# Group-norm statistics: one-pass second normalisation around the first pass's means, with the PE group sums and DVE arithmetic rewritten to match

A Trainium2 kernel in raw Bass, reviewed for correctness before it was run.

## The reference

~~~python
import numpy as np
import jax
import jax.numpy as jnp
def _softmax(x, axis=-1):
    return jax.nn.softmax(x, axis=axis)
def _gelu(x):
    return jax.nn.gelu(x, approximate=True)
def _silu(x):
    return jax.nn.silu(x)
def _sigmoid(x):
    return jax.nn.sigmoid(x)
def _layernorm(x, axis=-1, eps=1e-05):
    m = jnp.mean(x, axis=axis, keepdims=True)
    v = jnp.var(x, axis=axis, keepdims=True)
    return (x - m) / jnp.sqrt(v + eps)
def _scatter_add(tgt, idx, src, axis=0):
    return tgt.at[idx].add(src)
def _segment_sum(src, seg, n):
    return jax.ops.segment_sum(src, seg, n)
kernel_name = 'mk_conv_preact_d2_conv_nchw768_r2_e7c208'
def setup_inputs(seed: int=0):
    np.random.seed(seed)
    _w = jnp.asarray
    def _rec_inputs():
        import jax
        import jax.numpy as jnp
        _gk = jax.random.key(seed)
        x = -4.65e-05 + 0.9999 * jax.random.normal(jax.random.fold_in(_gk, 1), (16, 384, 32, 32), jnp.float32)
        return x
    x = _rec_inputs()
    def _L0_conv_setup():
        import jax, jax.numpy as jnp
        from jax import lax
        import numpy as np
        H = W = 32
        SCALE = 64.0
        STRIDE = 16
        CHAN_PER_POS = 16
        KSIZE = 3
        SIGMA = 0.5
        BATCH = 16
        def _init_offset_grid():
            offs = []
            n = 3
            for ih in range(-n, n + 1):
                for iw in range(-n, n + 1):
                    if ih == 0 and iw == 0:
                        continue
                    offs.append([iw * STRIDE / SCALE, ih * STRIDE / SCALE])
            return np.array(offs, dtype=np.float32)
        def _displace(x, offset):
            B, C, h, w = x.shape
            F_off = offset.shape[0]
            bind = C // F_off
            off_px = offset * SCALE
            off_int = lax.stop_gradient(jnp.round(off_px))
            sub = off_px - off_int
            dx = jnp.repeat(off_int[:, 0].astype(jnp.int32), bind)
            dy = jnp.repeat(off_int[:, 1].astype(jnp.int32), bind)
            iy = jnp.arange(h)[None, :] - dy[:, None]
            ix = jnp.arange(w)[None, :] - dx[:, None]
            vy = (iy >= 0) & (iy < h)
            vx = (ix >= 0) & (ix < w)
            iyc = jnp.clip(iy, 0, h - 1)
            ixc = jnp.clip(ix, 0, w - 1)
            ch = jnp.arange(C)
            shifted = x[:, ch[:, None, None], iyc[:, :, None], ixc[:, None, :]]
            mask = (vy[:, :, None] & vx[:, None, :]).astype(x.dtype)
            shifted = shifted * mask[None]
            r = jnp.arange(KSIZE, dtype=x.dtype) - KSIZE // 2
            fx = r[None, :]
            fy = r[:, None]
            kx = fx[None] + sub[:, 0][:, None, None]
            ky = fy[None] + sub[:, 1][:, None, None]
            kern = jnp.exp(-(kx * kx + ky * ky) / (2.0 * SIGMA * SIGMA))
            kern = kern / kern.sum(axis=(1, 2), keepdims=True)
            kern_c = jnp.repeat(kern, bind, axis=0)
            out = lax.conv_general_dilated(shifted, kern_c[:, None, :, :], window_strides=(1, 1), padding='SAME', feature_group_count=C, dimension_numbers=('NCHW', 'OIHW', 'NCHW'))
            return out
        key = jax.random.key(seed)
        k1, k2 = jax.random.split(key)
        C = 48 * CHAN_PER_POS
        x = jax.random.normal(k1, (BATCH, C, H, W), dtype=jnp.float32)
        offset = jnp.asarray(_init_offset_grid()) + 0.01 * jax.random.normal(k2, (48, 2), dtype=jnp.float32)
        return {'x': x, 'offset': offset}
    _L0_conv_all = _L0_conv_setup()
    _L0_conv_in = {k: v for k, v in _L0_conv_all.items() if k in ('offset',)}
    del _L0_conv_all
    def _L1_conv_setup():
        import math
        import jax, jax.numpy as jnp
        import numpy as np
        DIM = 384
        TARGET_DIM = 512
        def _hadamard_matrix(n: int) -> np.ndarray:
            H = np.array([[1.0]], dtype=np.float32)
            while H.shape[0] < n:
                H = np.block([[H, H], [H, -H]])
            return H / math.sqrt(n)
        _H = jnp.asarray(_hadamard_matrix(TARGET_DIM))
        key = jax.random.key(seed)
        x = jax.random.normal(key, (16, 384, 56, 56), dtype=jnp.float32)
        return {'x': x}
    _L1_conv_all = _L1_conv_setup()
    _L1_conv_in = {k: v for k, v in _L1_conv_all.items() if k in ()}
    del _L1_conv_all
    return {'x': x, 'L0_conv_offset': _L0_conv_in['offset']}
def reference(x, L0_conv_offset):
    import jax
    import jax.numpy as jnp
    def _L0_conv_ref(x, offset):
        import jax, jax.numpy as jnp
        from jax import lax
        import numpy as np
        H = W = 32
        SCALE = 64.0
        STRIDE = 16
        CHAN_PER_POS = 16
        KSIZE = 3
        SIGMA = 0.5
        BATCH = 16
        def _init_offset_grid():
            offs = []
            n = 3
            for ih in range(-n, n + 1):
                for iw in range(-n, n + 1):
                    if ih == 0 and iw == 0:
                        continue
                    offs.append([iw * STRIDE / SCALE, ih * STRIDE / SCALE])
            return np.array(offs, dtype=np.float32)
        def _displace(x, offset):
            B, C, h, w = x.shape
            F_off = offset.shape[0]
            bind = C // F_off
            off_px = offset * SCALE
            off_int = lax.stop_gradient(jnp.round(off_px))
            sub = off_px - off_int
            dx = jnp.repeat(off_int[:, 0].astype(jnp.int32), bind)
            dy = jnp.repeat(off_int[:, 1].astype(jnp.int32), bind)
            iy = jnp.arange(h)[None, :] - dy[:, None]
            ix = jnp.arange(w)[None, :] - dx[:, None]
            vy = (iy >= 0) & (iy < h)
            vx = (ix >= 0) & (ix < w)
            iyc = jnp.clip(iy, 0, h - 1)
            ixc = jnp.clip(ix, 0, w - 1)
            ch = jnp.arange(C)
            shifted = x[:, ch[:, None, None], iyc[:, :, None], ixc[:, None, :]]
            mask = (vy[:, :, None] & vx[:, None, :]).astype(x.dtype)
            shifted = shifted * mask[None]
            r = jnp.arange(KSIZE, dtype=x.dtype) - KSIZE // 2
            fx = r[None, :]
            fy = r[:, None]
            kx = fx[None] + sub[:, 0][:, None, None]
            ky = fy[None] + sub[:, 1][:, None, None]
            kern = jnp.exp(-(kx * kx + ky * ky) / (2.0 * SIGMA * SIGMA))
            kern = kern / kern.sum(axis=(1, 2), keepdims=True)
            kern_c = jnp.repeat(kern, bind, axis=0)
            out = lax.conv_general_dilated(shifted, kern_c[:, None, :, :], window_strides=(1, 1), padding='SAME', feature_group_count=C, dimension_numbers=('NCHW', 'OIHW', 'NCHW'))
            return out
        return _displace(x, offset)
    def _L1_conv_ref(x):
        import math
        import jax, jax.numpy as jnp
        import numpy as np
        DIM = 384
        TARGET_DIM = 512
        def _hadamard_matrix(n: int) -> np.ndarray:
            H = np.array([[1.0]], dtype=np.float32)
            while H.shape[0] < n:
                H = np.block([[H, H], [H, -H]])
            return H / math.sqrt(n)
        _H = jnp.asarray(_hadamard_matrix(TARGET_DIM))
        B, C, Hs, Ws = x.shape
        xr = jnp.transpose(x, (0, 2, 3, 1)).reshape(-1, DIM)
        xp = jnp.pad(xr, ((0, 0), (0, TARGET_DIM - DIM)))
        y = xp @ _H.astype(x.dtype)
        y = y[:, :DIM]
        y = y.reshape(B, Hs, Ws, C)
        return jnp.transpose(y, (0, 3, 1, 2))
    def _gn(v, G=32, eps=1e-05):
        B_, C_, H_, W_ = v.shape
        g = v.reshape(B_, G, C_ // G, H_, W_)
        m = jnp.mean(g, axis=(2, 3, 4), keepdims=True)
        s = jnp.var(g, axis=(2, 3, 4), keepdims=True)
        return ((g - m) / jnp.sqrt(s + eps)).reshape(v.shape)
    def _ln_c(v, eps=1e-06):
        m = jnp.mean(v, axis=1, keepdims=True)
        s = jnp.var(v, axis=1, keepdims=True)
        return (v - m) / jnp.sqrt(s + eps)
    def _ln_t(v, eps=1e-05):
        m = jnp.mean(v, axis=-1, keepdims=True)
        s = jnp.var(v, axis=-1, keepdims=True)
        return (v - m) / jnp.sqrt(s + eps)
    def _to_tokens(v):
        B_, C_, H_, W_ = v.shape
        return v.reshape(B_, C_, H_ * W_).transpose(0, 2, 1)
    def _from_tokens(t, like):
        B_, C_, H_, W_ = like.shape
        return t.transpose(0, 2, 1).reshape(B_, C_, H_, W_)
    x = x + _L0_conv_ref(_gn(x), L0_conv_offset)
    x = x + _L1_conv_ref(_gn(x))
    return x
_drawn_inputs = setup_inputs
def setup_inputs(seed=0):
    import zlib
    import numpy as np
    out = dict(_drawn_inputs(seed))
    spreads = {}
    factors = {}
    for name, (base, spread) in spreads.items():
        noise = np.random.default_rng([zlib.crc32(name.encode()), seed]).standard_normal(out[name].shape)
        drawn = base * np.exp(spread * noise) if base else spread * noise
        out[name] = jnp.asarray(drawn.astype(out[name].dtype))
    for name, factor in factors.items():
        out[name] = (out[name] * factor).astype(out[name].dtype)
    return out
~~~

## The kernel before

This version passed the check below.

Parts that the change does not touch are left out, as marked.

~~~python
import numpy as np
import concourse.bass as bass
from concourse import mybir
from contextlib import ExitStack
FP32 = mybir.dt.float32
FP16 = mybir.dt.float16
INT32 = mybir.dt.int32
ALU = mybir.AluOpType
ACT = mybir.ActivationFunctionType
AX = mybir.AxisListType
BATCH, CHANNELS, HEIGHT, WIDTH = 16, 384, 32, 32
PIXELS = HEIGHT * WIDTH
OFFSETS = 48
BIND = CHANNELS // OFFSETS
PX_SCALE = 64.0
CT = CHANNELS // 128
GROUP = CHANNELS // 32
EPS = 1e-5
TARGET = 512
ROUND = 12582912.0
FAR = 31.5
HALF_SCALE = 256.0
RING = 12
EXTRA = BATCH - RING
DEEP = 3
EARLY = 2
FAST = 9
TAPS_X, TAPS_Y = WIDTH, 6
MORE_LINKS = 33
CHUNKS = 8
LATE_PATCH = {4: (0, 1), 5: (2,), 6: (3,), 7: (4, 5)}
SUM_PAIRS = [(a, b) for a in range(CT) for b in range(CT) if abs(a - b) <= 1]
CLUSTER = 8
CLUSTERS = OFFSETS // CLUSTER
SP_CLUSTERS, ACT_CLUSTERS = (0, 1, 2), (5, 4, 3)
POOL_LOW = range(3, BATCH, 2)
G_IOTA, G_DX, G_DY, G_NEAR = 0, 48, 83, 92
G_ROW = G_NEAR + 44
G_COL = G_ROW + CHUNKS
G_SPAN = G_COL + 1
G_INSIDE = G_SPAN + WIDTH + 2
G_EYE = G_INSIDE + WIDTH + 2
G_SUM = G_EYE + 128
G_END = G_SUM + 128 * len(SUM_PAIRS)
def geometry_constants():
# ... lines 46 to 48 left out
    g[:, G_IOTA:G_IOTA + OFFSETS] = np.arange(OFFSETS)
    g[:, G_DX:G_DX + 32] = xi[:, None] - np.arange(32)[None]
    g[:, G_DX + 32:G_DX + 35] = [-1, 0, 1]
    g[:, G_DY:G_DY + 6] = yi[:, None] - np.arange(6)[None] + 1
    g[:, G_DY + 6:G_DY + 9] = [-1, 0, 1]
    g[:, G_NEAR:G_NEAR + 44] = np.abs(g[:, G_DX:G_DX + 44]) <= 1
    g[:, G_ROW:G_ROW + CHUNKS] = 4 * np.arange(CHUNKS)[None] + yi[:, None]
    g[:, G_COL] = xi
    g[:, G_SPAN:G_INSIDE] = np.arange(-1, WIDTH + 1)
    g[:, G_INSIDE + 1:G_INSIDE + 1 + WIDTH] = 1
    g[:, G_EYE:G_EYE + 128] = np.eye(128)
    for n, (a, b) in enumerate(SUM_PAIRS):
        g[:, G_SUM + 128 * n:G_SUM + 128 * (n + 1)] = (128 * b + p[:, None]) // GROUP == (128 * a + p[None]) // GROUP
    return g
def hadamard_constants():
    h = np.array([[1.0]], np.float32)
    while h.shape[0] < 128:
        h = np.block([[h, h], [h, -h]])
    return np.concatenate([h, -h], axis=1).astype(np.float16)
def place_of(i):
    return (i - EXTRA) % RING
def blocks_in(u):
    return (FAST - u + DEEP - 1) // DEEP
def build(nc, x_pad, offset, geo, had, out):
    ds = bass.ds
    x1_rows = nc.dram_tensor("x1_rows", [CHANNELS, BATCH * PIXELS], FP32).ap()
    stat_rows = nc.dram_tensor("stat_rows", [CHANNELS, BATCH * 2], FP32).ap()
    gn_rows = nc.dram_tensor("gn_rows", [CHANNELS, BATCH * 2], FP32).ap()
# ... lines 77 to 79 left out
    with ctx:
        def sb(name, shape, dt=FP32):
            return ctx.enter_context(nc.sbuf_tensor(name, shape, dt))
        def sem(name):
            return ctx.enter_context(nc.semaphore(name))
        ring = sb("ring", [128, CT, RING, PIXELS])
        blk = sb("blk", [128, 2 * DEEP, PIXELS])
        other_a = sb("other_a", [128, PIXELS])
        parts = sb("parts", [128, 2, 2, CT, PIXELS], FP16)
        geo_sb = sb("geo_sb", [128, G_END])
        had_sb = sb("had_sb", [128, 2, 128], FP16)
        off_sb = sb("off_sb", [128, 2 * OFFSETS])
        rank = sb("rank", [128, OFFSETS])
        scrap = sb("scrap", [128, 4])
        count_f = sb("count_f", [128, 1])
        count_i = sb("count_i", [128, 1], INT32)
        sel = sb("sel", [128, FAST, 5])
        norm = sb("norm", [128, FAST, 2])
        view = sb("view", [128, FAST, CHUNKS + 1])
        place = sb("place", [128, FAST, 3], INT32)
        rows = sb("rows", [128, OFFSETS + CLUSTERS], INT32)
        halfstat = sb("halfstat", [128, 4, CT - 1, 2, 6])
        pivot = sb("pivot", [128, BATCH])
        sums = sb("sums", [128, 2, BATCH])
        stat = sb("stat", [128, CT, BATCH, 2])
        gn = sb("gn", [128, CT, BATCH, 2])
        tmp = sb("tmp", [128, 3, CT, BATCH])
        moment = sb("moment", [128, CT, BATCH])
        blk_gn = sb("blk_gn", [128, FAST, 2])
        blk_half = sb("blk_half", [128, DEEP, 2, 6])
        blk_stat = sb("blk_stat", [128, DEEP, 2])
        early = parts[:, :, :, :, :].rearrange("p a b c d -> p (a b c d)").bitcast(FP32)
        wide = early[:, 0:OFFSETS * OFFSETS]
        flip = early[:, 0:2 * PIXELS].rearrange("p (u j c) -> p u j c", u=2, c=128)
        conv_w = early[:, OFFSETS * OFFSETS:OFFSETS * OFFSETS + FAST * TAPS_Y * TAPS_X]\
            .rearrange("p (k y x) -> p k y x", k=FAST, y=TAPS_Y)
        spare = OFFSETS * OFFSETS + FAST * TAPS_Y * TAPS_X
        px = early[:, spare:spare + 5 * OFFSETS].rearrange("p (v f) -> p v f", v=5)
        spare += 5 * OFFSETS
        wk = early[:, spare:spare + 6 * OFFSETS].rearrange("p (v f) -> p v f", v=6)
        spare += 6 * OFFSETS
        taps = early[:, spare:spare + FAST * 44].rearrange("p (k d) -> p k d", k=FAST)
        spare += FAST * 44
        place_f = early[:, spare:spare + FAST * 3].rearrange("p (k d) -> p k d", k=FAST)
        axes = EARLY * 2
        in_view = wk.rearrange("p v f -> p (v f)")[:, 0:axes * (WIDTH + 2)].rearrange("p (k a c) -> p k a c", k=EARLY, a=2)
        product = wk.rearrange("p v f -> p (v f)")[:, axes * (WIDTH + 2):axes * (2 * WIDTH + 2)]\
            .rearrange("p (k a c) -> p k a c", k=EARLY, a=2)
        tap3 = wk.rearrange("p v f -> p (v f)")[:, axes * (2 * WIDTH + 2):axes * (2 * WIDTH + 5)]\
# ... lines 129 to 131 left out
        ps = [ctx.enter_context(nc.psum_tensor(f"ps{n}", [128, 2, 512], FP32)) for n in range(4)]
# ... lines 133 to 141 left out
        conv_w_done = sem("conv_w_done")
        sum_in = sem("sum_in")
        sum_done = sem("sum_done")
        std_in = sem("std_in")
        std_done = sem("std_done")
        gn_done = sem("gn_done")
        x_in = [sem(f"x_in{u}") for u in range(DEEP)]
        shift_in = [sem(f"shift_in{u}") for u in range(DEEP)]
# ... lines 150 to 186 left out
        block = ctx.enter_context(nc.Block())
        def bc(ap, shape):
            return ap.broadcast_to(shape)
        def first_tile(n):
# ... lines 191 to 196 left out
        def mix_a(eng, n):
            eng.wait_ge(xn_done[0], n + 1)
            eng.wait_ge(xn_done[2], n + 1)
            if n >= 2:
                eng.wait_ge(low_done[0], n - 1)
            eng.tensor_tensor(sum_a(n), first_tile(n), last_tile(n), ALU.add).then_inc(mixed[0], 1)
        def mix_b(eng, n):
            eng.wait_ge(mixed[0], n + 1)
            eng.tensor_tensor(last_tile(n), first_tile(n), last_tile(n), ALU.subtract).then_inc(mixed[1], 1)
        def low(eng, n, s, source):
            eng.wait_ge(high_done[s], n + 1)
            if n >= 2:
                eng.wait_ge(product_done, CT * (n - 1))
            eng.tensor_tensor(parts[:, n % 2, 1, s, :], source, parts[:, n % 2, 0, s, :], ALU.subtract).then_inc(low_done[s], 1)
        def patch(eng, clusters, first, count, signal, ready=None):
            def row_of(n):
                return eng.value_load(rows[0:1, n:n + 1], min_val=0, max_val=CHANNELS - BIND)
# ... lines 214 to 244 left out
        def _(sp):
            sp.dma_start(off_sb[:, :], bc(offset.rearrange("(a f) k -> a (f k)", a=1), [128, 2 * OFFSETS])).then_inc(const_in, 16)
            sp.dma_start(geo_sb[:, :], geo).then_inc(const_in, 16)
            sp.dma_start(had_sb[:, :, :], had.rearrange("p (s n) -> p s n", s=2)).then_inc(const_in, 16)
            def fetch_shifted(k):
# ... lines 250 to 273 left out
            for k in range(DEEP):
                fetch_plain(k)
            sp.wait_ge(gn_done, 1)
            sp.dma_start(gn_rows.rearrange("(t c) n -> c t n", t=CT), gn[:, :, :, :].rearrange("c t b k -> c t (b k)")).then_inc(gn_out, 16)
            sp.wait_ge(gn_out, 16)
            for k in range(EARLY):
# ... lines 280 to 312 left out
            for n in range(BATCH):
# ... lines 314 to 318 left out
                if n in LATE_PATCH:
                    if n == min(LATE_PATCH):
                        with sp.If(active > FAST):
                            sp.wait_ge(reload_done, 16 * EXTRA)
                            patch(sp, range(CLUSTERS), 0, EXTRA, more_patched)
                            sp.wait_ge(more_patched, 16 * 2 * OFFSETS)
                    patch(sp, LATE_PATCH[n], 0, EXTRA, late_patch_done, lambda: sp.wait_ge(reload_done, 16 * EXTRA))
            for u in range(2):
                sp.wait_ge(store_done[u], 16 * (BATCH // 2))
# ... lines 328 to 360 left out
        def _(act):
            act.wait_ge(exp_in, 1)
            act.activation(taps[:, :, :], taps[:, :, :], ACT.Exp, scale=-2.0).then_inc(exp_done, 1)
            for i in range(BATCH):
                act.wait_ge(load_done[i % 4], 16 * (i // 4 + 1))
# ... lines 366 to 371 left out
                act.activation(aside[1], image, ACT.Square,
                               bias=image[:, 0:1], scale=-1.0, accum_out=sums[:, 1, i:i + 1]).then_inc(sum_stat_done, 1)
                k = i - RING
                if 0 <= k < EARLY:
                    act.wait_ge(conv_w_done, 1)
                    act.wait_ge(flipped, k + 1)
                    for j in range(CHUNKS):
                        last = act.activation(flip[:, k, j, :], ps[k][:, j // 4, 128 * (j % 4):128 * (j % 4 + 1)],
                                              ACT.Copy, scale=view[:, k, j:j + 1])
                    last.then_inc(flip_masked, 1)
            act.wait_ge(std_in, 1)
            act.activation(tmp[:, 1, :, :], tmp[:, 1, :, :], ACT.Sqrt).then_inc(std_done, 1)
            def centre(k, u):
                act.wait_ge(shift_in[u], 16 * (k // DEEP + 1))
                act.wait_ge(gn_in[k], 16)
                act.activation(blk[:, DEEP + u, :], blk[:, DEEP + u, :], ACT.Identity,
                               bias=blk_gn[:, k, 0:1], scale=1.0).then_inc(centred, 1)
            act.wait_ge(gn_done, 1)
            act.dma_start(stat_rows.rearrange("(t c) n -> c t n", t=CT), stat[:, :, :, :].rearrange("c t b k -> c t (b k)")).then_inc(stat_out, 16)
            act.wait_ge(gn_out, 16)
            for k in range(EARLY, DEEP + EARLY):
# ... lines 393 to 396 left out
            with act.If(active > FAST):
                with act.Fori(FAST, OFFSETS) as k:
                    m = k - FAST
                    act.wait_ge(more_exp_in, m + 1)
                    act.activation(taps[:, 0:1, :], taps[:, 0:1, :], ACT.Exp, scale=-2.0).then_inc(more_exp_done, 1)
                    act.wait_ge(more_in, 48 * m + 48)
                    act.activation(blk[:, DEEP, :], blk[:, DEEP, :], ACT.Identity,
                                   bias=blk_gn[:, 0, 0:1], scale=1.0).then_inc(more_centred, 1)
            patch_kept(act, ACT_CLUSTERS, active)
            act.wait_ge(std_in, 2)
            act.activation(tmp[:, 1, :, :], tmp[:, 1, :, :], ACT.Sqrt).then_inc(std_done, 1)
            act.wait_ge(gn_done, 2)
            def normalise(n, t, target):
                i = n + EXTRA
                act.activation(target, ring[:, t, place_of(i), :], ACT.Identity,
                               bias=gn[:, t, i % BATCH, 1:2], scale=gn[:, t, i % BATCH, 0:1]).then_inc(xn_done[t], 1)
            def outer_tiles(n):
                if n == RING:
# ... lines 415 to 432 left out
            def high_b(n):
                act.wait_ge(mixed[1], n + 1)
                high(n, 1, last_tile(n))
            def high(n, s, source):
                act.activation(parts[:, n % 2, 0, s, :], source, ACT.Copy).then_inc(high_done[s], 1)
            act.wait_ge(patch_done, 16 * FAST)
            outer_tiles(0)
            middle_tile(0)
            for n in range(BATCH):
                if n == 0:
                    high_a(n)
                if n + 1 < BATCH:
                    outer_tiles(n + 1)
                if n > 0:
                    high_a(n)
                high_b(n)
                if n + 1 < BATCH:
                    middle_tile(n + 1)
        @block.tensor
        def _(pe):
            pe.wait_ge(const_in, 48)
            def group_sums(turn):
                for step in range(2):
                    pe.wait_ge(sum_in, 2 * turn + step + 1)
                    for n, (a, b) in enumerate(SUM_PAIRS):
                        last = pe.matmul(ps[0][:, step, BATCH * a:BATCH * (a + 1)],
                                         geo_sb[:, G_SUM + 128 * n:G_SUM + 128 * (n + 1)],
                                         stat[:, b, :, 0] if step == 0 else moment[:, b, :],
                                         start=(n == 0), stop=(n == len(SUM_PAIRS) - 1))
                    last.then_inc(sum_done, 1)
            eye = geo_sb[:, G_EYE:G_EYE + 128]
            def transpose_block(pixels, shifted):
                for j in range(CHUNKS):
                    last = pe.transpose(pixels[:, j // 4, 128 * (j % 4):128 * (j % 4 + 1)],
                                        shifted[:, 128 * j:128 * (j + 1)], eye)
                return last
            def convolve_block(sums, pixels, weights):
                for bank in range(2):
                    seen = 16 * bank
                    for j in range(3 * bank, 3 * bank + 5):
                        lo = max(4 * j - 1, 16 * bank)
                        hi = min(4 * j + 5, 16 * bank + 16)
                        for a, b in ((lo, seen), (seen, hi)):
                            if a < b:
                                last = pe.matmul(sums[:, bank, 32 * (a - 16 * bank):32 * (b - 16 * bank)],
                                                 pixels[:, j, :], weights[:, a - (4 * j - 1):b - (4 * j - 1), :],
                                                 start=(j == 3 * bank), stop=(j == 3 * bank + 4 and b == hi))
                        seen = hi
                return last
            def transposes(k):
                if k < EARLY:
                    pe.wait_ge(shift_in[k], 16)
                else:
                    pe.wait_ge(centred, k - EARLY + 1)
                if k >= 2:
                    pe.wait_ge(flip_masked, k - 1)
                transpose_block(ps[k % 2], blk[:, DEEP + k % DEEP, :]).then_inc(flipped, 1)
            def convolve(k):
                pe.wait_ge(flip_masked, k + 1)
                if 2 <= k < 2 + EARLY:
                    pe.wait_ge(partial_done, k - 1)
                elif k >= 2:
                    pe.wait_ge(x1_done, k - 1)
                convolve_block(ps[2 + k % 2], flip[:, k % 2], conv_w[:, k]).then_inc(convolved, 1)
            pe.wait_ge(conv_w_done, 1)
            for k in range(EARLY):
                transposes(k)
            for k in range(EARLY):
                convolve(k)
            group_sums(0)
            pe.wait_ge(gn_done, 1)
            transposes(EARLY)
            for k in range(EARLY, FAST):
                if k + 1 < FAST:
                    transposes(k + 1)
                convolve(k)
            pe.wait_ge(rank_done, 1)
            active = pe.value_load(count_i[0:1, 0:1], min_val=0, max_val=OFFSETS)
            with pe.If(active > FAST):
                pe.wait_ge(x1_done, FAST)
                with pe.Fori(FAST, OFFSETS) as k:
                    m = k - FAST
                    pe.wait_ge(more_centred, m + 1)
                    transpose_block(ps[0], blk[:, DEEP, :]).then_inc(more_flipped, 1)
                    pe.wait_ge(more_masked, m + 1)
                    pe.wait_ge(more_conv_w, m + 1)
                    convolve_block(ps[2], flip[:, 1], conv_w[:, 0]).then_inc(more_convolved, 1)
            group_sums(1)
            operands = (((2, 0), (0, 0)), ((2, 1), (0, 0)), ((2, 0), (1, 0)))
            for n in range(BATCH):
                for m in range(CT):
                    if CT * n + m >= 4:
                        pe.wait_ge(result_done, CT * n + m - 3)
                    sums = ps[(CT * n + m) % 4]
                    for at, (s, sign) in enumerate(operands[m]):
                        pe.wait_ge(low_done[s], n + 1)
                        for h in range(2):
                            for part in range(2):
                                last = pe.matmul(sums[:, h, :], had_sb[:, sign, :],
                                                 parts[:, n % 2, part, s, 512 * h:512 * (h + 1)],
                                                 start=(at == 0 and part == 0), stop=(at == 1 and part == 1))
                    last.then_inc(product_done, 1)
        @block.vector
        def _(dve):
            links = [0]
            def link(ins):
                links[0] += 1
                ins.then_inc(dve_link, 1)
                dve.wait_ge(dve_link, links[0])
            dve.wait_ge(const_in, 48)
            iota = geo_sb[:, G_IOTA:G_IOTA + OFFSETS]
            off_v = off_sb[:, :].rearrange("p (f k) -> p k f", k=2)
            o, rnd = wk[:, 0:2, :], px[:, 1:3, :]
            link(dve.tensor_scalar(o, off_v, PX_SCALE, 64.0, ALU.mult, ALU.min))
            link(dve.tensor_scalar(o, o, -64.0, None, ALU.max))
            link(dve.tensor_scalar(wk[:, 2:4, :], o, ROUND, None, ALU.add))
            link(dve.tensor_scalar(rnd, wk[:, 2:4, :], ROUND, None, ALU.subtract))
            link(dve.tensor_tensor(px[:, 3:5, :], o, rnd, ALU.subtract))
            dve.tensor_copy(px[:, 0, :], iota)
            link(dve.tensor_tensor(wk[:, 4:6, :], rnd, rnd, ALU.mult))
            link(dve.tensor_scalar(wk[:, 4:6, :], wk[:, 4:6, :], FAR * FAR, None, ALU.is_lt))
            link(dve.tensor_tensor(wk[:, 0, :], wk[:, 4, :], wk[:, 5, :], ALU.mult))
            link(dve.tensor_reduce(count_f[:, :], wk[:, 0, :], AX.X, ALU.add))
            dve.tensor_copy(count_i[:, :], count_f[:, :])
            link(dve.scalar_tensor_tensor(wk[:, 1, :], wk[:, 0, :], -float(OFFSETS), iota, ALU.mult, ALU.add))
            wide_v = wide.rearrange("p (f g) -> p f g", f=OFFSETS)
            full = [128, OFFSETS, OFFSETS]
            link(dve.tensor_tensor(wide_v, bc(wk[:, 1:2, :], full),
                                   bc(wk[:, 1, :].rearrange("p (f o) -> p f o", o=1), full), ALU.is_lt))
            link(dve.tensor_reduce(rank[:, :], wide_v, AX.X, ALU.add))
            link(dve.tensor_scalar(wk[:, 0, :], rank[:, :], float(BIND), None, ALU.mult))
            link(dve.tensor_reduce(wk[:, 1, 0:CLUSTERS], wk[:, 0, :].rearrange("p (a b) -> p a b", b=CLUSTER), AX.X, ALU.min))
            dve.tensor_copy(rows[:, 0:OFFSETS], wk[:, 0, :])
            dve.tensor_copy(rows[:, OFFSETS:], wk[:, 1, 0:CLUSTERS]).then_inc(rank_done, 1)
            def slot_parameters(slot_ids, n, link, placed, exp_in, exp_done, exp_count, weighed):
                keep = slice(0, n)
                shape = [128, n, OFFSETS]
                hit = wide[:, 0:n * OFFSETS].rearrange("p (k f) -> p k f", k=n)
                pick = wide[:, n * OFFSETS:2 * n * OFFSETS].rearrange("p (k f) -> p k f", k=n)
                rank_v = rank[:, :].rearrange("p (o f) -> p o f", o=1)
                link(dve.tensor_tensor(hit, bc(rank_v, shape), bc(slot_ids, shape), ALU.is_equal))
                for v in range(5):
                    link(dve.tensor_tensor(pick, hit, bc(px[:, v:v + 1, :], shape), ALU.mult))
                    link(dve.tensor_reduce(sel[:, keep, v], pick, AX.X, ALU.add))
                f, dx, dy = sel[:, keep, 0:1], sel[:, keep, 1:2], sel[:, keep, 2:3]
                link(dve.tensor_scalar(place_f[:, keep, 0:1], f, float(BIND), None, ALU.mult))
                link(dve.tensor_scalar(place_f[:, keep, 1:2], f, float(BIND * PIXELS), float(PIXELS), ALU.mult, ALU.add))
                link(dve.scalar_tensor_tensor(place_f[:, keep, 2:3], dy, -float(WIDTH), dx, ALU.mult, ALU.subtract))
                link(dve.tensor_scalar(place_f[:, keep, 2:3], place_f[:, keep, 2:3], 1.0 - PIXELS, PIXELS - 1.0, ALU.max, ALU.min))
# ... lines 582 to 588 left out
                link(dve.tensor_tensor(view[:, keep, 0:CHUNKS], bc(geo_sb[:, G_ROW:G_ROW + CHUNKS].rearrange("p (o d) -> p o d", o=1), [128, n, CHUNKS]),
                                       bc(dy, [128, n, CHUNKS]), ALU.subtract))
                link(dve.tensor_tensor(view[:, keep, CHUNKS:], bc(geo_sb[:, G_COL:G_COL + 1].rearrange("p (o d) -> p o d", o=1), [128, n, 1]),
                                       dx, ALU.subtract))
                link(dve.tensor_scalar(view[:, keep, :], view[:, keep, :], 15.5, None, ALU.subtract))
                link(dve.tensor_tensor(view[:, keep, :], view[:, keep, :], view[:, keep, :], ALU.mult))
                link(dve.tensor_scalar(view[:, keep, :], view[:, keep, :], 256.0, None, ALU.is_lt))
                link(dve.tensor_tensor(view[:, keep, 0:CHUNKS], view[:, keep, 0:CHUNKS], bc(view[:, keep, CHUNKS:], [128, n, CHUNKS]), ALU.mult))
                dve.wait_ge(exp_done, exp_count)
                link(dve.tensor_tensor(taps[:, keep, :], taps[:, keep, :],
                                       bc(geo_sb[:, G_NEAR:G_NEAR + 44].rearrange("p (o d) -> p o d", o=1), [128, n, 44]), ALU.mult))
                link(dve.tensor_reduce(norm[:, keep, 0:1], taps[:, keep, 32:35], AX.X, ALU.add))
                link(dve.tensor_reduce(norm[:, keep, 1:2], taps[:, keep, 41:44], AX.X, ALU.add))
                link(dve.reciprocal(norm[:, keep, :], norm[:, keep, :]))
                link(dve.tensor_tensor(taps[:, keep, 0:32], taps[:, keep, 0:32], bc(norm[:, keep, 0:1], [128, n, 32]), ALU.mult))
                link(dve.tensor_tensor(taps[:, keep, 35:41], taps[:, keep, 35:41], bc(norm[:, keep, 1:2], [128, n, 6]), ALU.mult))
# ... lines 605 to 608 left out
            def slot_ids(k, n):
                return geo_sb[:, ds(G_IOTA + k, n)].rearrange("p (k o) -> p k o", o=1)
            slot_parameters(slot_ids(0, FAST), FAST, link, place_done, exp_in, exp_done, 1, conv_w_done)
            def combine(i):
                dve.wait_ge(stat_done, i + 1)
                for t in range(CT - 1):
                    last = dve.bn_aggr(stat[:, t, i, :], halfstat[:, i % 4, t, :, :].rearrange("p h s -> p (h s)"))
                return last
            for i in range(BATCH):
                dve.wait_ge(load_done[i % 4], 16 * (i // 4 + 1))
                for t in range(CT - 1):
                    for h in range(2):
                        last = dve.bn_stats(halfstat[:, i % 4, t, h, :], ring[:, t, place_of(i), 512 * h:512 * (h + 1)])
                last.then_inc(stat_done, 1)
                if i >= 1:
                    combine(i - 1)
            link(combine(BATCH - 1))
            dve.wait_ge(sum_stat_done, BATCH)
            deviation, second_moment = tmp[:, 1, 0, :], tmp[:, 2, 0, :]
            link(dve.tensor_scalar(deviation, sums[:, 0, :], 1.0 / PIXELS, None, ALU.mult))
            dve.tensor_tensor(stat[:, CT - 1, :, 0], pivot[:, :], deviation, ALU.subtract)
            link(dve.tensor_tensor(second_moment, deviation, deviation, ALU.mult))
            link(dve.scalar_tensor_tensor(stat[:, CT - 1, :, 1], sums[:, 1, :], 1.0 / PIXELS, second_moment, ALU.mult, ALU.subtract))
            def early_shares():
                keep, shape = slice(0, EARLY), [128, EARLY, 2, WIDTH]
                wide_shape = [128, EARLY, 2, WIDTH + 2]
                def const(at):
                    return bc(geo_sb[:, at:at + WIDTH + 2].rearrange("p (k a c) -> p k a c", k=1, a=1), wide_shape)
                link(dve.tensor_tensor(in_view, const(G_SPAN), bc(sel[:, keep, 1:3].rearrange("p k (a o) -> p k a o", o=1), wide_shape), ALU.subtract))
                link(dve.tensor_scalar(in_view, in_view, 15.5, None, ALU.subtract))
                link(dve.tensor_tensor(in_view, in_view, in_view, ALU.mult))
                link(dve.tensor_scalar(in_view, in_view, 256.0, None, ALU.is_lt))
                dve.tensor_tensor(tap3[:, :, 0, :], taps[:, keep, 32:35], bc(norm[:, keep, 0:1], [128, EARLY, 3]), ALU.mult)
                dve.tensor_tensor(tap3[:, :, 1, :], taps[:, keep, 41:44], bc(norm[:, keep, 1:2], [128, EARLY, 3]), ALU.mult)
                link(dve.tensor_tensor(in_view, in_view, const(G_INSIDE), ALU.mult))
                for d in range(3):
                    link(dve.tensor_tensor(product if d else share, in_view[:, :, :, d:d + WIDTH], bc(tap3[:, :, :, d:d + 1], shape), ALU.mult))
                    if d:
                        link(dve.tensor_tensor(share, share, product, ALU.add))
            def groupnorm(turn, second):
                mean = stat[:, :, :, 0]
                var = stat[:, :, :, 1]
                dve.memset(scrap[:, 0:1], 0.0).then_inc(sum_in, 1)
                if not second:
                    early_shares()
                dve.wait_ge(sum_done, 2 * turn + 1)
                group_mean, variance, rstd = (tmp[:, n, :, :] for n in range(3))
                def summed(step):
                    return ps[0][:, step, 0:CT * BATCH].rearrange("p (t b) -> p t b", t=CT)
                link(dve.tensor_scalar(group_mean, summed(0), 1.0 / GROUP, None, ALU.mult))
                link(dve.tensor_tensor(moment[:, :, :], mean, group_mean, ALU.subtract))
                link(dve.tensor_tensor(moment[:, :, :], moment[:, :, :], moment[:, :, :], ALU.mult))
                dve.tensor_tensor(moment[:, :, :], moment[:, :, :], var, ALU.add).then_inc(sum_in, 1)
                dve.wait_ge(sum_done, 2 * turn + 2)
                dve.tensor_scalar(variance, summed(1), 1.0 / GROUP, EPS, ALU.mult, ALU.add).then_inc(std_in, 1)
                dve.wait_ge(std_done, turn + 1)
                link(dve.reciprocal(rstd, variance))
                first, other = gn[:, :, :, 0], gn[:, :, :, 1]
                if not second:
                    dve.tensor_scalar(first, group_mean, -1.0, None, ALU.mult)
                    link(dve.tensor_copy(other, rstd))
                else:
                    link(dve.tensor_scalar(first, rstd, HALF_SCALE, None, ALU.mult))
                    link(dve.scalar_tensor_tensor(other, group_mean, -1.0, first, ALU.mult, ALU.mult))
                dve.memset(scrap[:, 1:2], 0.0).then_inc(gn_done, 1)
            groupnorm(0, False)
            def mask_pixels(pixels, shifted, k):
                return dve.tensor_tensor(pixels, shifted[:, :, :].rearrange("p a (j c) -> p (a j) c", c=128),
                                         bc(view[:, k, 0:CHUNKS].rearrange("p (j o) -> p j o", o=1), [128, CHUNKS, 128]), ALU.mult)
            def add_displaced(x1, sums, rstd):
                return dve.scalar_tensor_tensor(x1, sums[:, :, :].rearrange("p a n -> p (a n)"), rstd, x1, ALU.mult, ALU.add)
            def mask_block(k):
                dve.wait_ge(flipped, k + 1)
                if k >= 2:
                    dve.wait_ge(convolved, k - 1)
                mask_pixels(flip[:, k % 2], ps[k % 2], k).then_inc(flip_masked, 1)
            def partial(k):
                u = k % DEEP
                dve.wait_ge(convolved, k + 1)
                dve.wait_ge(x_in[u], 16 * (k // DEEP + 1))
                return add_displaced(blk[:, u, :], ps[2 + k % 2], blk_gn[:, k, 1:2])
            def finish(k):
                u = k % DEEP
                dve.wait_ge(x1_done, k + 1)
                for h in range(2):
                    last = dve.bn_stats(blk_half[:, u, h, :], blk[:, u, 512 * h:512 * (h + 1)])
                link(last)
                dve.bn_aggr(blk_stat[:, u, :], blk_half[:, u, :, :].rearrange("p h s -> p (h s)")).then_inc(blk_stat_done, 1)
            for k in range(EARLY):
# ... lines 698 to 702 left out
            for k in range(EARLY):
                dve.wait_ge(mean_share, k + 1)
                dve.wait_ge(partial_done, k + 1)
                dve.tensor_tensor(blk[:, k, :], blk[:, k, :], aside[k], ALU.add).then_inc(x1_done, 1)
                finish(k)
                if k == 0:
# ... lines 709 to 715 left out
            with dve.If(active > FAST):
# ... lines 717 to 719 left out
                with dve.Fori(FAST, OFFSETS) as k:
                    m = k - FAST
                    step = [0]
                    def more(ins):
                        step[0] += 1
                        ins.then_inc(more_link, 1)
                        dve.wait_ge(more_link, MORE_LINKS * m + step[0])
                    slot_parameters(slot_ids(k, 1), 1, more, more_placed, more_exp_in, more_exp_done, m + 1, more_conv_w)
                    dve.wait_ge(more_flipped, m + 1)
                    mask_pixels(flip[:, 1], ps[0], 0).then_inc(more_masked, 1)
                    dve.wait_ge(more_convolved, m + 1)
                    more(add_displaced(blk[:, 0, :], ps[2], blk_gn[:, 0, 1:2]))
                    for h in range(2):
                        last = dve.bn_stats(blk_half[:, 0, h, :], blk[:, 0, 512 * h:512 * (h + 1)])
                    more(last)
                    dve.memset(scrap[:, 2:3], 0.0)
                    dve.bn_aggr(blk_stat[:, 0, :], blk_half[:, 0, :, :].rearrange("p h s -> p (h s)")).then_inc(more_ready, 1)
                    dve.wait_ge(more_out, 32 * m + 32)
                    dve.memset(scrap[:, 3:4], 0.0)
                    assert step[0] == MORE_LINKS, step[0]
            dve.wait_ge(stat_patched, 16)
            groupnorm(1, True)
            def result(n, m):
                i = n + EXTRA
                dve.wait_ge(product_done, CT * n + m + 1)
                dve.scalar_tensor_tensor(ring[:, m, place_of(i), :], ps[(CT * n + m) % 4][:, :, :].rearrange("p a n -> p (a n)"),
                                         1.0 / (HALF_SCALE * float(np.sqrt(TARGET))), ring[:, m, place_of(i), :],
                                         ALU.mult, ALU.add).then_inc(result_done, 1)
            mix_a(dve, 0)
            mix_b(dve, 0)
            low(dve, 0, 2, middle)
            for n in range(BATCH):
                low(dve, n, 0, sum_a(n))
                if n >= 1:
                    result(n - 1, 1)
                low(dve, n, 1, last_tile(n))
                if n >= 1:
                    result(n - 1, 2)
                if n + 1 < BATCH and n + 1 not in POOL_LOW:
                    low(dve, n + 1, 2, middle)
                result(n, 0)
            for m in range(1, CT):
                result(BATCH - 1, m)
def kernel(x, L0_conv_offset):
# ... lines 764 to 768 left out
    arrays = {"x_pad": x_pad, "offset": np.ascontiguousarray(L0_conv_offset),
              "geo": geometry_constants(), "had": hadamard_constants()}
    nc = bacc.Bacc("TRN2", target_bir_lowering=False, num_devices=1)
    args = [nc.dram_tensor(name, a.shape, mybir.dt.from_np(a.dtype), kind="ExternalInput").ap() for name, a in arrays.items()]
    out = nc.dram_tensor("out", (BATCH, CHANNELS, HEIGHT, WIDTH), FP32, kind="ExternalOutput").ap()
    build(nc, *args, out)
    r = run_bass_kernel_spmd(nc, [arrays], core_ids=[0])
    return r.results[0]["out"]
~~~

## The change

The second group norm used to need two PE round trips: one for group means, then one for centred moments. The new version keeps the first norm's `group_mean` as a pivot. It sends the deviations and their second moments through the block-diagonal matmul together, and recovers the mean as pivot plus shift and the variance as the second moment minus the shift squared. The first norm stays two-pass, but writes its negated mean and reciprocal deviation straight into `gn`, which saves a copy and overlaps one instruction with the square root.

~~~diff
--- before.py
+++ after.py
@@ -103,9 +103,9 @@
         sums = sb("sums", [128, 2, BATCH])
         stat = sb("stat", [128, CT, BATCH, 2])
         gn = sb("gn", [128, CT, BATCH, 2])
         tmp = sb("tmp", [128, 3, CT, BATCH])
-        moment = sb("moment", [128, CT, BATCH])
+        moment = sb("moment", [128, CT, 2, BATCH])
         blk_gn = sb("blk_gn", [128, FAST, 2])
         blk_half = sb("blk_half", [128, DEEP, 2, 6])
         blk_stat = sb("blk_stat", [128, DEEP, 2])
         early = parts[:, :, :, :, :].rearrange("p a b c d -> p (a b c d)").bitcast(FP32)
@@ -450,17 +450,17 @@
                     middle_tile(n + 1)
         @block.tensor
         def _(pe):
             pe.wait_ge(const_in, 48)
-            def group_sums(turn):
-                for step in range(2):
-                    pe.wait_ge(sum_in, 2 * turn + step + 1)
-                    for n, (a, b) in enumerate(SUM_PAIRS):
-                        last = pe.matmul(ps[0][:, step, BATCH * a:BATCH * (a + 1)],
-                                         geo_sb[:, G_SUM + 128 * n:G_SUM + 128 * (n + 1)],
-                                         stat[:, b, :, 0] if step == 0 else moment[:, b, :],
-                                         start=(n == 0), stop=(n == len(SUM_PAIRS) - 1))
-                    last.then_inc(sum_done, 1)
+            def group_sums(count, bank, values):
+                pe.wait_ge(sum_in, count)
+                for n, (a, b) in enumerate(SUM_PAIRS):
+                    rhs = values(b)
+                    width = rhs.shape[-1]
+                    last = pe.matmul(ps[0][:, bank, width * a:width * (a + 1)],
+                                     geo_sb[:, G_SUM + 128 * n:G_SUM + 128 * (n + 1)], rhs,
+                                     start=(n == 0), stop=(n == len(SUM_PAIRS) - 1))
+                last.then_inc(sum_done, 1)
             eye = geo_sb[:, G_EYE:G_EYE + 128]
             def transpose_block(pixels, shifted):
                 for j in range(CHUNKS):
                     last = pe.transpose(pixels[:, j // 4, 128 * (j % 4):128 * (j % 4 + 1)],
@@ -498,9 +498,10 @@
             for k in range(EARLY):
                 transposes(k)
             for k in range(EARLY):
                 convolve(k)
-            group_sums(0)
+            group_sums(1, 0, lambda b: stat[:, b, :, 0])
+            group_sums(2, 1, lambda b: moment[:, b, 1, :])
             pe.wait_ge(gn_done, 1)
             transposes(EARLY)
             for k in range(EARLY, FAST):
                 if k + 1 < FAST:
@@ -516,9 +517,9 @@
                     transpose_block(ps[0], blk[:, DEEP, :]).then_inc(more_flipped, 1)
                     pe.wait_ge(more_masked, m + 1)
                     pe.wait_ge(more_conv_w, m + 1)
                     convolve_block(ps[2], flip[:, 1], conv_w[:, 0]).then_inc(more_convolved, 1)
-            group_sums(1)
+            group_sums(3, 0, lambda b: moment[:, b, :, :].rearrange("p k b -> p (k b)"))
             operands = (((2, 0), (0, 0)), ((2, 1), (0, 0)), ((2, 0), (1, 0)))
             for n in range(BATCH):
                 for m in range(CT):
                     if CT * n + m >= 4:
@@ -644,35 +645,27 @@
                 for d in range(3):
                     link(dve.tensor_tensor(product if d else share, in_view[:, :, :, d:d + WIDTH], bc(tap3[:, :, :, d:d + 1], shape), ALU.mult))
                     if d:
                         link(dve.tensor_tensor(share, share, product, ALU.add))
-            def groupnorm(turn, second):
-                mean = stat[:, :, :, 0]
-                var = stat[:, :, :, 1]
-                dve.memset(scrap[:, 0:1], 0.0).then_inc(sum_in, 1)
-                if not second:
-                    early_shares()
-                dve.wait_ge(sum_done, 2 * turn + 1)
-                group_mean, variance, rstd = (tmp[:, n, :, :] for n in range(3))
-                def summed(step):
-                    return ps[0][:, step, 0:CT * BATCH].rearrange("p (t b) -> p t b", t=CT)
-                link(dve.tensor_scalar(group_mean, summed(0), 1.0 / GROUP, None, ALU.mult))
-                link(dve.tensor_tensor(moment[:, :, :], mean, group_mean, ALU.subtract))
-                link(dve.tensor_tensor(moment[:, :, :], moment[:, :, :], moment[:, :, :], ALU.mult))
-                dve.tensor_tensor(moment[:, :, :], moment[:, :, :], var, ALU.add).then_inc(sum_in, 1)
-                dve.wait_ge(sum_done, 2 * turn + 2)
-                dve.tensor_scalar(variance, summed(1), 1.0 / GROUP, EPS, ALU.mult, ALU.add).then_inc(std_in, 1)
-                dve.wait_ge(std_done, turn + 1)
-                link(dve.reciprocal(rstd, variance))
-                first, other = gn[:, :, :, 0], gn[:, :, :, 1]
-                if not second:
-                    dve.tensor_scalar(first, group_mean, -1.0, None, ALU.mult)
-                    link(dve.tensor_copy(other, rstd))
-                else:
-                    link(dve.tensor_scalar(first, rstd, HALF_SCALE, None, ALU.mult))
-                    link(dve.scalar_tensor_tensor(other, group_mean, -1.0, first, ALU.mult, ALU.mult))
-                dve.memset(scrap[:, 1:2], 0.0).then_inc(gn_done, 1)
-            groupnorm(0, False)
+            mean, var = stat[:, :, :, 0], stat[:, :, :, 1]
+            group_mean, variance, rstd = (tmp[:, n, :, :] for n in range(3))
+            first_moment, second_moment = moment[:, :, 0, :], moment[:, :, 1, :]
+            def centre_moments():
+                link(dve.tensor_tensor(first_moment, mean, group_mean, ALU.subtract))
+                link(dve.tensor_tensor(second_moment, first_moment, first_moment, ALU.mult))
+                dve.tensor_tensor(second_moment, second_moment, var, ALU.add).then_inc(sum_in, 1)
+            dve.memset(scrap[:, 0:1], 0.0).then_inc(sum_in, 1)
+            early_shares()
+            dve.wait_ge(sum_done, 1)
+            by_tile = [ps[0][:, bank, 0:CT * BATCH].rearrange("p (t b) -> p t b", t=CT) for bank in range(2)]
+            link(dve.tensor_scalar(group_mean, by_tile[0], 1.0 / GROUP, None, ALU.mult))
+            centre_moments()
+            dve.wait_ge(sum_done, 2)
+            dve.tensor_scalar(variance, by_tile[1], 1.0 / GROUP, EPS, ALU.mult, ALU.add).then_inc(std_in, 1)
+            dve.tensor_scalar(gn[:, :, :, 0], group_mean, -1.0, None, ALU.mult)
+            dve.wait_ge(std_done, 1)
+            link(dve.reciprocal(gn[:, :, :, 1], variance))
+            dve.memset(scrap[:, 1:2], 0.0).then_inc(gn_done, 1)
             def mask_pixels(pixels, shifted, k):
                 return dve.tensor_tensor(pixels, shifted[:, :, :].rearrange("p a (j c) -> p (a j) c", c=128),
                                          bc(view[:, k, 0:CHUNKS].rearrange("p (j o) -> p j o", o=1), [128, CHUNKS, 128]), ALU.mult)
             def add_displaced(x1, sums, rstd):
@@ -737,9 +730,22 @@
                     dve.wait_ge(more_out, 32 * m + 32)
                     dve.memset(scrap[:, 3:4], 0.0)
                     assert step[0] == MORE_LINKS, step[0]
             dve.wait_ge(stat_patched, 16)
-            groupnorm(1, True)
+            centre_moments()
+            dve.wait_ge(sum_done, 3)
+            by_tile = ps[0][:, 0, 0:2 * CT * BATCH].rearrange("p (t k b) -> p t k b", t=CT, k=2)
+            shift, square = rstd, first_moment
+            link(dve.tensor_scalar(shift, by_tile[:, :, 0, :], 1.0 / GROUP, None, ALU.mult))
+            dve.tensor_scalar(variance, by_tile[:, :, 1, :], 1.0 / GROUP, EPS, ALU.mult, ALU.add)
+            link(dve.tensor_tensor(square, shift, shift, ALU.mult))
+            dve.tensor_tensor(variance, variance, square, ALU.subtract).then_inc(std_in, 1)
+            link(dve.tensor_tensor(group_mean, group_mean, shift, ALU.add))
+            dve.wait_ge(std_done, 2)
+            link(dve.reciprocal(rstd, variance))
+            scale, bias = gn[:, :, :, 0], gn[:, :, :, 1]
+            link(dve.tensor_scalar(scale, rstd, HALF_SCALE, None, ALU.mult))
+            dve.scalar_tensor_tensor(bias, group_mean, -1.0, scale, ALU.mult, ALU.mult).then_inc(gn_done, 1)
             def result(n, m):
                 i = n + EXTRA
                 dve.wait_ge(product_done, CT * n + m + 1)
                 dve.scalar_tensor_tensor(ring[:, m, place_of(i), :], ps[(CT * n + m) % 4][:, :, :].rearrange("p a n -> p (a n)"),
~~~

## The check

The check is the build for the chip, then a run in the instruction-level simulator with its race detector on. The run must end, and the outputs must be finite and agree with the reference within bounds. The ways it can end:

A. it passes
B. a data race: two accesses to the same memory (SBUF, PSUM or DRAM) that nothing orders, a PSUM bank conflict among them
C. a semaphore race: a wait that different increments can meet, or an increment or clear that is not ordered with a wait and can change what the wait sees
D. deadlock or hang: instructions wait on each other for ever, whether the build finds the cycle, the simulator stops, or the run times out
E. NaN or inf turns up in an output or on the way
F. wrong values: finite, but they differ from the reference by more than the check allows
G. a read of memory that was never written or still holds another tile's data, or an access out of bounds
H. the build refuses the kernel: no space, an operand or instruction that the hardware rules do not allow, or a check of the builder such as low-precision accumulation
I. the chip stops the program with an error

## The review, before the run

**Semaphore counts.**
- `sum_in` is raised by the memset (1) and by the two `centre_moments()` calls (2, 3). PE waits for 1, 2 and 3 in `group_sums(1, 0, …)`, `(2, 1, …)` and `(3, 0, …)`.
- `sum_done` is raised once per call, and DVE waits for 1, 2, 3.
- `std_in`, `std_done` and `gn_done` each reach 2, as ACT's unchanged waits expect.
- Each of these has one incrementing engine in the visible code, and the handshake alternates. No cycle or ambiguous wait appears.

**PSUM `ps[0]`.**
- First turn: bank 0 holds means and bank 1 moments. PE next writes `ps[0]` in `transposes(EARLY)`, after `pe.wait_ge(gn_done, 1)`, which follows both DVE reads.
- Second turn: seven matmuls of width 32 write columns 0:96 of bank 0. Only n == 0 has `start`, so bits are cleared once; first writes at a = 1 and 2 overwrite and later ones accumulate. This is the old idiom at twice the width.
- PE starts after `sum_in` reaches 3, which DVE raises after its last mask reads of `ps[0]`.
- The next PE write to `ps[0]` is product 0. It waits on `low_done[2]` and `low_done[0]`, both raised for n = 0 by DVE after it has read `by_tile`. No bank conflict.

**Layout.**
- `moment[:, b, :, :]` flattens as (k b). Output columns are 32·a + 16·k + b, and the view `(t k b)` with t=3, k=2 reads exactly that.
- The first turn takes `moment[:, b, 1, :]`, width 16, matching `(t b)`.

**`tmp` and `moment` reuse.**
- `group_mean` is `tmp[:, 0]` and must now survive until the second turn. Visible writers in between touch none of it: ACT's square root uses `tmp[:, 1]`, and the deviation scratch in `tmp[:, 1:3]` precedes the first turn.
- `shift` takes `tmp[:, 2]`. It is last read by the linked `group_mean` addition, before `reciprocal(rstd, variance)` overwrites it.
- `square` overwrites `first_moment` after `sum_done` 3, when PE has finished reading.
- The second `second_moment` write follows PE's first-turn read through `sum_done` 2.

**Same-engine order on DVE.**
- The unlinked `variance` write is followed by linked `square`. Its wait covers both in order before the subtraction, a pattern already used in the passing version.
- The subtraction alone raises `std_in`, so ACT cannot see the unsubtracted value. The `group_mean` update running beside the square root touches different columns.
- `scale` is linked before `bias`, and `bias` raises `gn_done`, so both halves of `gn` are complete at 2.
- First turn: `gn[…, 0]` is written before the linked reciprocal, and the memset signals after it.
- The old DMA read of `gn` was finished long before the second write: ACT waits for `gn_out` before the second square root.

**Python names.** `second_moment` was already bound to `tmp[:, 2, 0, :]`. That value is used before rebinding, and `centre_moments` resolves the name when called, so it gets `moment[:, :, 1, :]`.

**Space.** `moment` grows by 192 bytes per partition. The visible tensors total about 210,208 bytes, of which `ring` is 147,456 and `blk` and `parts` 24,576 each. The Trainium skill's SBUF page gives about 208 KiB usable (212,992 bytes), leaving roughly 2.7 KB before alignment padding.

**Numerics.**
- The pivot is constant within a group up to rounding. With d = channel mean − pivot, mean = pivot + E[d] and variance = E[d² + var] − E[d]².
- Both sums are divided by GROUP, and EPS is added once.
- The shift is small beside a variance near 1 or above, so cancellation is negligible.
- `bias` = −mean·scale includes HALF_SCALE, as before.

**Uninitialised reads.** All 96 PSUM columns, both halves of `moment`, and all of `tmp` that is read are written first.

**Least trusted place.** The longer life of `tmp[:, 0]` across left-out lines. A scratch use there, harmless before because the mean was recomputed, would now corrupt the pivot. Nothing visible suggests one.

Chances: A 0.93, B 0.02, C 0.01, D 0.01, E 0.005, F 0.015, G 0.002, H 0.007, I 0.001.

Forecast: A.

## The result

The version passed the check.

## Why

The run passed, and no earlier attempt or ablated run is shown. The explanation therefore rests on the printed code and on this one pass.

**Handshake counts.** `sum_in` is raised by the memset and by the two `centre_moments()` calls, so it reaches 1, 2 and 3. PE waits on exactly those values through `group_sums(1, …)`, `(2, …)` and `(3, …)`. DVE then waits for `sum_done` at 1, 2 and 3. Had the second turn kept the old counts, `pe.wait_ge(sum_in, 4)` would never have been met and the kernel would have hung (not run).

**PSUM bank 0, second turn.** Seven matmuls of width 32 fill columns 0:96, and only the first has `start=(n == 0)`. Tiles a = 1 and a = 2 find their written-bits clear and overwrite; later pairs add. A `start` per tile would have cleared the bits of the other tiles. In the printed order all pairs of one tile are adjacent, so each tile is complete before the next begins, and on a chip clearing bits would leave its data alone; in an order that interleaved the tiles, a later pair of an open tile would there overwrite its partial sum (not run).

**Layout.** PE writes column 32·a + 16·k + b, and DVE reads with `"p (t k b) -> p t k b", t=CT, k=2`. Swapping t and k in that view would mix tiles with moments and give wrong values, and a shift read in place of a second moment could put a negative number under the square root (not run).

**The pivot.** `centre_moments()` subtracts `group_mean` from the second turn's means, and the shift is added back by `link(dve.tensor_tensor(group_mean, group_mean, shift, ALU.add))`. The variance is E[d² + var] − E[d]², which holds for any pivot that is the same for all channels of a group. What matters is that `tmp[:, 0]` is group-constant when the second turn starts and unchanged until that addition. Between the two `centre_moments()` calls the visible code writes only `tmp[:, 1]` of `tmp`: DVE's `variance` and ACT's square root.

**Reuse of scratch.** `square` is `first_moment`, which PE reads in the third sum. DVE writes `square` there only after `dve.wait_ge(sum_done, 3)`. `shift` is `rstd`; its last read is the linked addition, before `reciprocal(rstd, variance)`. Without that link, only DVE's program order would separate the addition's read from the reciprocal's write, since `std_in` is raised before the addition; what the race detector would say to that is not shown.

**The square root's operand.** `std_in` sits on the subtraction `dve.tensor_tensor(variance, variance, square, ALU.subtract)`, not on the earlier write of `variance`. On the earlier write, ACT would have raced with the subtraction.

**`gn`.** The second write to it waits for `std_done` 2. ACT raises that after its own `act.wait_ge(gn_out, 16)`, so the DMA out of the first `gn` has ended. `scale` is linked before the instruction that writes `bias` and raises `gn_done`.

**Not settled.** The pass does not show how close the outputs came to the bound, whether the change is faster, or what inputs with large means would do. It exercised only the given inputs. The branch under `active > FAST` is in the program, but nothing printed says whether the run took it.

## On a chip

The pass shows no run on a chip. In the second turn `variance` is written without a link and read two DVE instructions later; the Trainium skill's page "VectorE: DVE Perf Modes" says a same-engine read after a write can be stale, and that a semaphore or one intervening DVE instruction removes this; here the `square` instruction intervenes, and its own semaphore is waited on before the read. Timing and the chip's own arithmetic remain open, with nothing shown.

## The review in hindsight

The forecast was right. What decided it was following each reused name to its storage: `shift` to `tmp[:, 2]`, `square` to `moment[:, :, 0, :]`, and `group_mean` to a `tmp[:, 0]` that now has to live across the whole first layer. The first two were closed by a wait or a link; the third rested on there being no visible writer, and the left-out lines stayed open until the run. The counts of `sum_in` and `sum_done` and the column formula 32·a + 16·k + b settled the handshake and the layout.

Two places could have been tighter. The warning that a scratch use of `tmp[:, 0]` "would now corrupt the pivot" is a little too strong: another group-constant value there before the second turn would cancel out in exact arithmetic. The harm comes from a value that differs within a group, from one so far from the means that the subtraction loses precision, or from a change between the subtraction and the add-back.

The account of `ps[0]` in the first turn also left out ACT's early reads of it when it fills `flip`. They are ordered, since `convolve` waits on `flip_masked` before `group_sums(1, …)` in PE's program, and the change did not touch that.

## What to carry to other kernels

When a two-pass statistic becomes one pass around a pivot, check that the pivot is constant over the reduced set, that it is close enough to the mean for the subtraction of squares to keep its precision, and that its buffer survives from the subtraction to the add-back. When the number of handshakes changes, recount every increment against every absolute wait value. When a matmul output is widened to carry two quantities, write out the column formula on the writing side and compare it with the reader's view, and, when groups in disjoint columns share a bank on the same partitions, check that no matmul issued there after the first has `start` while one of the groups is still open.
